# A change to a kernel

A Trainium2 kernel in raw Bass. Each change is traced through the code before it is run; then its result is given, and at the end why.

## The inputs

From the reference program:

~~~python
kernel_name = 'mk_lm_tower_d1_tok_ids1024_r4_3bb9a3'
~~~

The reference program's inputs, by name, type and shape:

~~~text
x: int32 [8, 256]
L0_tok_emb: float32 [7500, 256]
L0_tok_attn_w: float32 [4, 4, 256, 256]
L0_tok_attn_b: float32 [4, 4, 256]
L0_tok_ln_a: float32 [4, 2, 256]
L0_tok_ln_b: float32 [4, 2, 256]
L0_tok_w1: float32 [4, 256, 1024]
L0_tok_b1: float32 [4, 1024]
L0_tok_w2: float32 [4, 1024, 256]
L0_tok_b2: float32 [4, 256]
L0_tok_norm_a: float32 [256]
L0_tok_norm_b: float32 [256]
L0_attn_gamma: float32 [256]
L0_attn_w_qkv: float32 [256, 3072]
L0_attn_w_out: float32 [1024, 256]
L0_attn_pm_k: float32 [16, 16, 64]
L0_attn_pm_v: float32 [16, 16, 64]
L0_ffn_gate_w: float32 [256, 16]
L0_ffn_gate_b: float32 [16]
L0_ffn_ew1: float32 [16, 256, 512]
L0_ffn_ew3: float32 [16, 256, 512]
L0_ffn_ew2: float32 [16, 512, 256]
L0_ffn_sw1: float32 [2, 256, 512]
L0_ffn_sw3: float32 [2, 256, 512]
L0_ffn_sw2: float32 [2, 512, 256]
~~~

## The kernel

This version passes the check below. Parts that the changes do not touch are left out, as marked.

~~~python
import concourse.bass as bass
from concourse import mybir
from contextlib import ExitStack
import numpy as np
F32 = mybir.dt.float32
I32 = mybir.dt.int32
U32 = mybir.dt.uint32
ALU = mybir.AluOpType
ACT = mybir.ActivationFunctionType
AX = mybir.AxisListType
P = 128
B, S, D = 8, 256, 256
NT = S // P
KD = D // P
PAIRS = B // 2
L, H, DK, F, V = 4, 16, 16, 1024, 7500
FT = F // P
TOK_EPS = 1e-6
HEADS2, DH2, PM = 16, 64, 16
INNER = HEADS2 * DH2
# ... lines 21 to 23 left out
E, TOPK, HID, SHARED = 16, 2, 512, 2
N = B * S
CAP = -(-(N * TOPK * 5) // (E * 4))
HT = HID // P
NEG = float(np.finfo(np.float32).min)
C_LNA, C_LNB, C_BQ, C_BK, C_B1, COLS = 0, 4, 8, 10, 12, 20
R_BV, R_BO, R_B2 = 0, 1, 2
BANKS = 4
class Tally:
# ... lines 33 to 40 left out
    def wait(self, eng, n=None, t=None):
        base = self.base if t is None else t * self.per
        eng.wait_ge(self.sem, base + self.credit + (self.n if n is None else n))
    def whole(self):
        assert self.n == self.per, (self.sem, self.n, self.per)
def embed_and_encoder(nc, io, h, wqkv, wout, s_w2):
    ctx = ExitStack()
    with ctx:
        sb = lambda name, shape, dt=F32: ctx.enter_context(nc.sbuf_tensor(name, shape, dt))
        pb = lambda name, shape: ctx.enter_context(nc.psum_tensor(name, shape, F32))
# ... lines 51 to 53 left out
        rows = [sb(f"rows{i}", [P, 3, D]) for i in range(2)]
        wqkvo = [w[:, 0:2048].rearrange("p (t k n) -> p t k n", t=4, k=KD) for w in weights]
        w1 = [w[:, 2048:4096].rearrange("p (k n) -> p k n", k=KD) for w in weights]
        w2 = [w[:, 4096:6144].rearrange("p (k n) -> p k n", k=FT) for w in weights]
        ident = sb("ident", [P, P])
        qmask = sb("qmask", [P, 2])
        half = sb("half", [P, NT])
        idx = sb("idx", [P, B * NT], I32)
        idxf = sb("idxf", [P, B * NT])
        idxn = sb("idxn", [P, B * NT])
        idxu = sb("idxu", [P, B * NT], U32)
        pe_sb = sb("pe_sb", [P, NT, D])
# ... lines 66 to 68 left out
        den = [sb(f"den{a}", [P, NT]) for a in range(2)]
        rstd = [sb(f"rstd{a}", [P, NT]) for a in range(2)]
        yn = [sb(f"yn{a}", [P, NT, D]) for a in range(2)]
# ... lines 72 to 84 stand in the diff
        bank = [pb(f"bank{i}", [P, 512]) for i in range(BANKS)]
        ptp = [pb(f"ptp{i}", [P, 2, NT, P]) for i in range(2)]
# ... lines 87 to 94 stand in the diff
        place = {u: (i % BANKS, i // BANKS) for i, u in enumerate(order)}
        s_const = sem("s_const")
        s_idx = sem("s_idx")
        s_gather = sem("s_gather")
        s_h = sem("s_h")
        s_w = [sem(f"s_w{i}") for i in range(2)]
# ... lines 101 to 109 stand in the diff
        def acquire(pe, t, u):
            b, use = place[u]
            pe.wait_ge(s_free[b], t * USES + use + 1)
# ... lines 113 to 119 left out
        def release(ins, u):
            ins.then_inc(s_free[place[u][0]], 1)
        def evacuated(eng, t, u):
            b, use = place[u]
            eng.wait_ge(s_free[b], t * USES + use + 2)
# ... lines 125 to 131 left out
        def _(sp):
            sp.dma_start(idx[:], io["idx"]).then_inc(s_idx, 16)
            sp.dma_start(pe_sb[:], io["pe"]).then_inc(s_const, 16)
            sp.dma_start(ident[:], io["ident"]).then_inc(s_const, 16)
            sp.dma_start(qmask[:], io["qmask"]).then_inc(s_const, 16)
            for l in range(L):
                if l >= 2:
                    sp.wait_ge(sems["dve_step"], FIRST + names["dve_step"] * (l - 1) * PAIRS)
                sp.dma_start(weights[l % 2][:], io["wtok"][l]).then_inc(s_w[l % 2], 16)
                sp.dma_start(cols[l % 2][:], io["cols"][l]).then_inc(s_w[l % 2], 16)
                sp.dma_start(rows[l % 2][:], io["rows"][l].partition_broadcast(P)).then_inc(s_w[l % 2], 16)
# ... lines 143 to 145 left out
        def _(pool):
            nc.gpsimd.memset(half[:], 0.5).then_inc(sems["sd_ready"], 1)
# ... lines 148 to 151 left out
            pool.wait_ge(sems["sd_ready"], 1)
            T = tallies()
            for l2, lp, p, t in turns(pool):
                for k in range(4):
                    a = k % 2
                    T["var_ready"].wait(pool, k + 1, t)
                    nc.gpsimd.tensor_tensor(sd[a][:], mv[a][:, :, 1], half[:], ALU.pow).then_inc(sems["sd_ready"], 1)
        @block.tensor
        def _(pe):
            pe.wait_ge(s_const, 48)
            for l2, lp, p, t in turns(pe):
# ... lines 163 to 165 left out
                wq, wk, wv, wo = (wqkvo[lp][:, i] for i in range(4))
                def transposed(a, name, src, ready, n):
                    g = acquire(pe, t, (a, name, 0))
                    T[ready].wait(pe, n)
                    for k in range(KD):
                        for i in range(NT):
                            last = pe.transpose(g[:, k * S + i * P:k * S + i * P + P],
                                                src[:, i, k * P:(k + 1) * P], ident[:])
                    filled(last, (a, name, 0))
# ... lines 175 to 188 left out
                def scores(grp):
# ... lines 190 to 193 left out
                    qt, c = (grp % 4) // 2, grp % 2
# ... lines 195 to 204 left out
                def turn_probs(u):
                    a, i = divmod(u, 16)
                    if u >= 2:
                        T["pt_dve" if u % 2 == 0 else "pt_act"].wait(pe, u // 2)
                    evacuated(pe, t, (a, "S", i))
                    for x in range(2):
                        for kb in range(NT):
                            last = pe.transpose(ptp[u % 2][:, x, kb, :], probs[u % 8][:, x, kb * P:(kb + 1) * P], ident[:])
                    last.then_inc(sems["pt_full"], 1)
                def pv(u):
                    a, i = divmod(u, 16)
                    if i == 0:
                        evacuated(pe, t, (a, "v", 0))
# ... lines 218 to 229 stand in the diff
                    evacuated(pe, t, (a, "y2T", 0))
                    for i in range(4):
                        u = (a, "w1", i)
                        g = acquire(pe, t, u)
                        for m in range(2):
                            f = 2 * i + m
                            for k in range(KD):
                                last = pe.matmul(g[:, m * S:(m + 1) * S], w1[lp][:, k, f * P:(f + 1) * P],
                                                 yT[a][:, k, :], start=(k == 0), stop=(k == KD - 1))
                        filled(last, u)
                def ffn_down(a):
                    for i in range(4):
                        evacuated(pe, t, (a, "w1", i))
                    token_major(a, "w2", aT[a], w2[lp], FT)
                if True:
                    transposed(0, "yT", yn[0], "yn_ready", 1)
                    transposed(1, "yT", yn[1], "yn_ready", 2)
                    pe.wait_ge(s_w[lp], l2 * (16 * NLOAD) + 16 * NLOAD)
                    for a in range(2):
                        evacuated(pe, t, (a, "yT", 0))
                        feature_major(a, "q", wq)
                        feature_major(a, "k", wk)
                        token_major(a, "v", yT[a], wv, KD)
                    for grp in range(9):
# ... lines 254 to 262 stand in the diff
                                u = 4 * (grp - 1) + j
                                turn_probs(u)
                                if u >= 2:
# ... lines 266 to 275 stand in the diff
                    ffn_up(1)
                    ffn_down(1)
        @block.scalar
        def _(act):
            for l2, lp, p, t in turns(act):
# ... lines 281 to 283 left out
                def y_out(a, name, ln):
                    u = (a, name, 0)
                    g = take(act, t, u)
                    for k in range(KD):
                        last = nc.scalar.activation(yT[a][:, k, :], g[:, k * S:(k + 1) * S], ACT.Identity,
                                                    scale=cols[lp][:, C_LNA + 2 * ln + k:C_LNA + 2 * ln + k + 1],
                                                    bias=cols[lp][:, C_LNB + 2 * ln + k:C_LNB + 2 * ln + k + 1])
                    release(last, u)
                def exps(u):
                    a, i = divmod(u, 16)
                    un = (a, "S", i)
                    T["max_ready"].wait(act, u + 1)
                    g = bank[place[un][0]]
                    qt, c, j = i // 8, (i // 4) % 2, i % 4
                    for x in range(2):
                        col = qt * H + 8 * c + 2 * j + x
                        last = nc.scalar.activation(probs[u % 8][:, x, :], g[:, x * S:(x + 1) * S], ACT.Exp,
                                                    bias=nmax[a][:, col:col + 1], accum_out=rsum[a][:, col:col + 1])
                    release(last, un)
# ... lines 303 to 312 stand in the diff
                    for m in range(2):
                        f = 2 * i + m
                        last = nc.scalar.activation(aT[a][:, f, :], g[:, m * S:(m + 1) * S], ACT.Relu,
                                                    bias=cols[lp][:, C_B1 + f:C_B1 + f + 1])
                    release(last, u)
                if True:
                    act.wait_ge(s_w[lp], l2 * (16 * NLOAD) + 16 * NLOAD)
                    y_out(0, "yT", 0)
                    y_out(1, "yT", 0)
                    for a in range(2):
                        u = (a, "k", 0)
                        g = take(act, t, u)
                        for m in range(KD):
                            last = nc.scalar.activation(kT[a][:, m, :], g[:, m * S:(m + 1) * S], ACT.Identity,
                                                        bias=cols[lp][:, C_BK + m:C_BK + m + 1])
                        release(last, u)
                    for grp in range(9):
                        for j in range(4):
# ... lines 331 to 343 stand in the diff
        @block.vector
        def _(dve):
# ... lines 346 to 348 left out
            step = sems["dve_step"]
            nc.vector.tensor_copy(idxf[:], idx[:]).then_inc(step, 1)
            dve.wait_ge(step, 1)
            nc.vector.tensor_scalar(idxn[:], idxf[:], 0.0, float(V), ALU.is_lt, ALU.mult).then_inc(step, 1)
            dve.wait_ge(step, 2)
            nc.vector.tensor_tensor(idxf[:], idxf[:], idxn[:], ALU.add).then_inc(step, 1)
            dve.wait_ge(step, 3)
            nc.vector.tensor_scalar(idxn[:], idxf[:], 0.0, float(V - 1), ALU.max, ALU.min).then_inc(step, 1)
# ... lines 357 to 362 stand in the diff
            for l2, lp, p, t in turns(dve):
                T = tallies()
                for x in T.values():
                    x.turn(t)
                T["dve_step"].credit = FIRST
                chain = T["dve_step"]
                def link(ins):
                    chain.up(ins)
                def after():
                    chain.wait(dve)
# ... lines 373 to 375 left out
                def stats_of(a):
# ... lines 377 to 383 left out
                    last.then_inc(sems["var_ready"], 1)
                def normalise(a, k):
                    T["sd_ready"].credit = 1
                    T["sd_ready"].wait(dve, k)
# ... lines 388 to 391 left out
                    for i in range(NT):
                        last = nc.vector.tensor_scalar(yn[a][:, i, :], h[:, 2 * p + a, i, :], mv[a][:, i, 0:1],
                                                       rstd[a][:, i:i + 1], ALU.subtract, ALU.mult)
                    last.then_inc(sems["yn_ready"], 1)
                def q_out(a):
                    u = (a, "q", 0)
                    g = take(dve, t, u)
                    for odd in range(2):
                        for m in range(KD):
                            last = nc.vector.tensor_scalar(qm[a][:, odd, m, :], g[:, m * S:(m + 1) * S],
                                                           cols[lp][:, C_BQ + m:C_BQ + m + 1], qmask[:, odd:odd + 1],
                                                           ALU.add, ALU.mult)
                    release(last, u)
# ... lines 405 to 412 stand in the diff
                    g = take(dve, t, (a, "S", i))
                    qt, c, j = i // 8, (i // 4) % 2, i % 4
                    col = qt * H + 8 * c + 2 * j
                    nc.vector.tensor_reduce(nmax[a][:, col:col + 2], g[:].rearrange("p (x s) -> p x s", x=2),
                                            AX.X, ALU.max, negate=True).then_inc(sems["max_ready"], 1)
# ... lines 418 to 432 stand in the diff
                    ins = nc.vector.tensor_tensor(h[:, 2 * p + a], h[:, 2 * p + a], g[:].rearrange("p (i d) -> p i d", i=NT), ALU.add)
                    release(ins, u)
                    evacuated(dve, t, u)
                    return nc.vector.tensor_tensor(h[:, 2 * p + a], h[:, 2 * p + a],
                                                   rows[lp][:, row:row + 1, :].to_broadcast((P, NT, D)), ALU.add)
                def relu(a, i):
                    u = (a, "w1", i)
                    g = take(dve, t, u)
                    for m in range(2):
                        f = 2 * i + m
                        last = nc.vector.tensor_scalar(aT[a][:, f, :], g[:, m * S:(m + 1) * S],
                                                       cols[lp][:, C_B1 + f:C_B1 + f + 1], 0.0, ALU.add, ALU.max)
                    release(last, u)
                if True:
                    dve.wait_ge(s_w[lp], l2 * (16 * NLOAD) + 16 * NLOAD)
# ... lines 448 to 454 left out
                    for grp in range(9):
                        for j in range(4):
                            if grp < 8:
# ... lines 458 to 465 stand in the diff
                    o_norm(1)
                    relu(0, 2)
                    relu(0, 3)
                    link(residual(1, "wo", R_BO))
                    stats_of(1)
                    normalise(1, 4)
                    link(residual(0, "w2", R_B2))
                    relu(1, 2)
                    relu(1, 3)
                    link(residual(1, "w2", R_B2))
                    chain.whole()
def windowed_attention(nc, io, h, wqkv, wout, s_w2):
    ctx = ExitStack()
    with ctx:
        sb = lambda name, shape, dt=F32: ctx.enter_context(nc.sbuf_tensor(name, shape, dt))
        pb = lambda name, shape: ctx.enter_context(nc.psum_tensor(name, shape, F32))
        sem = lambda name: ctx.enter_context(nc.semaphore(name))
        ident = sb("w_ident", [P, P])
# ... lines 484 to 487 left out
        pmv = sb("pmv", [PM, INNER])
# ... lines 489 to 496 left out
        yn = [sb(f"w_yn{a}", [P, NT, D]) for a in range(2)]
# ... lines 498 to 500 left out
        v = [sb(f"w_v{a}", [P, NT, INNER]) for a in range(2)]
        nmax = [sb(f"w_nmax{a}", [P, NT * HEADS2]) for a in range(2)]
        rsum = [sb(f"w_rsum{a}", [P, NT * HEADS2]) for a in range(2)]
# ... lines 504 to 510 stand in the diff
        ptp = [pb(f"w_ptp{i}", [P, 2, 2, P]) for i in range(2)]
        ops = [pb(f"w_ops{i}", [P, 512]) for i in range(2)]
        order = [(a, "yT", 0) for a in (0, 1)]
        order += [(a, n, i) for a in (0, 1) for n in "qkv" for i in range(4)]
        for g in range(8):
# ... lines 516 to 524 stand in the diff
        s_const = sem("w_const")
# ... lines 526 to 532 stand in the diff
        def tallies(t):
            T = {n: Tally(sems[n], per) for n, per in names.items()}
            for x in T.values():
# ... lines 536 to 547 left out
        def release(ins, u):
            ins.then_inc(s_free[place[u][0]], 1)
        def evacuated(eng, t, u):
            b, use = place[u]
            eng.wait_ge(s_free[b], t * USES + use + 2)
# ... lines 553 to 559 left out
        def _(pool):
            nc.gpsimd.memset(expo[:, 0, :], 0.5).then_inc(sems["sd_ready"], 1)
            nc.gpsimd.memset(expo[:, 1, :], -0.5).then_inc(sems["sd_ready"], 1)
            pool.wait_ge(sems["sd_ready"], 2)
            with pool.Fori(0, PAIRS) as t:
                T = tallies(t)
                for k in range(4):
                    a = k % 2
                    T["var_ready"].wait(pool, k + 1)
                    if k < 2:
                        ins = nc.gpsimd.tensor_tensor(sd[a][:], mv[a][:, :, 1], expo[:, 0, :], ALU.pow)
                    else:
                        ins = nc.gpsimd.tensor_tensor(sd2[a][:], den[a][:], expo[:, 1, :], ALU.pow)
                    ins.then_inc(sems["sd_ready"], 1)
        @block.tensor
        def _(pe):
            pe.wait_ge(s_const, 16 * NCONST)
            pe.wait_ge(s_w2, 32)
            with pe.Fori(0, PAIRS) as t:
                T = tallies(t)
                def y_T(a):
                    u = (a, "yT", 0)
                    g = acquire(pe, t, u)
                    T["yn_ready"].wait(pe, 1 + a)
# ... lines 584 to 621 left out
                def turn_probs(u):
                    a, i = divmod(u, 16)
                    if u >= 2:
                        T["pt_dve" if u % 2 == 0 else "pt_act"].wait(pe, u // 2)
                    evacuated(pe, t, (a, "S", i))
                    for x in range(2):
                        pe.transpose(ptp[u % 2][0:PM, x, 1, :], probs[u % 8][:, x, 0:PM], ident[:])
                        last = pe.transpose(ptp[u % 2][:, x, 0, :], probs[u % 8][:, x, PM:KEYS2], ident[:])
                    last.then_inc(sems["pt_full"], 1)
                def pv(u):
# ... lines 632 to 661 stand in the diff
                                             start=(k == 0), stop=(k == CT - 1))
                    filled(last, u)
                y_T(0)
                y_T(1)
                project(0)
                project(1)
                for grp in range(9):
                    if grp < 8:
# ... lines 670 to 677 stand in the diff
                            turn_probs(u)
                            if u >= 2:
# ... lines 680 to 687 stand in the diff
            act.wait_ge(s_const, 16 * NCONST)
            with act.Fori(0, PAIRS) as t:
                T = tallies(t)
                def y_out(a):
                    u = (a, "yT", 0)
                    g = take(act, t, u)
                    for k in range(KD):
                        last = nc.scalar.activation(yT[a][:, k, :], g[:, k * S:(k + 1) * S], ACT.Copy, scale=gamma[:, k:k + 1])
                    release(last, u)
                def exps(u):
                    a, i = divmod(u, 16)
                    un = (a, "S", i)
                    T["max_ready"].wait(act, u + 1)
# ... lines 701 to 705 left out
                                                    bias=nmax[a][:, col:col + 1], accum_out=rsum[a][:, col:col + 1])
                    release(last, un)
                def copy_pt(u):
# ... lines 709 to 720 stand in the diff
                    for i in range(4):
                        u = (a, "q", i)
                        g = take(act, t, u)
                        release(nc.scalar.activation(qT[a][:, 2 * i:2 * i + 2, :], g[:].rearrange("p (x s) -> p x s", x=2),
                                                     ACT.Copy, scale=float(DH2 ** -0.5)), u)
                    for i in range(2):
                        u = (a, "v", 2 * i)
                        g = take(act, t, u)
                        release(nc.scalar.activation(v[a][:, i, 0:512], g[:], ACT.Copy), u)
                for grp in range(9):
# ... lines 731 to 742 stand in the diff
                nc.vector.memset(scratch[:, i:i + 1], 0.0).then_inc(s_free[i], 1)
            dve.wait_ge(s_const, 16 * NCONST)
            for a in range(2):
                last = nc.vector.tensor_copy(kT[a][:, :, 0, 0:PM], pmk[:, :, 0, :])
                last = nc.vector.tensor_copy(kT[a][:, :, 1, 0:PM], pmk[:, :, 0, :])
            last.then_inc(sems["dve_step"], 1)
            with dve.Fori(0, PAIRS) as t:
                T = tallies(t)
                chain = T["dve_step"]
                chain.credit = FIRST
                T["sd_ready"].credit = 2
                def link(ins):
                    chain.up(ins)
                def after():
                    chain.wait(dve)
# ... lines 758 to 769 left out
                def encoder_norm(a):
                    T["sd_ready"].wait(dve, 1 + a)
# ... lines 772 to 783 left out
                def norms(a):
# ... lines 785 to 788 left out
                    nc.vector.tensor_tensor(den[a][:], den[a][:], mv2[a][:, :, 1], ALU.add).then_inc(sems["var_ready"], 1)
                def normalise(a):
                    T["sd_ready"].wait(dve, 3 + a)
                    for i in range(NT):
                        last = nc.vector.tensor_scalar(yn[a][:, i, :], h[:, 2 * t + a, i, :], mv2[a][:, i, 0:1],
                                                       sd2[a][:, i:i + 1], ALU.subtract, ALU.mult)
                    last.then_inc(sems["yn_ready"], 1)
                def mask_scores(u):
                    a, i = divmod(u, 16)
                    g = take(dve, t, (a, "S", i))
                    gv = g[:, 0:2 * KEYS2].rearrange("p (x s) -> p x s", x=2)
                    link(nc.vector.tensor_tensor(gv, gv, mask[:].to_broadcast((P, 2, KEYS2)), ALU.add))
                def row_max(u):
# ... lines 802 to 805 left out
                    nc.vector.tensor_reduce(nmax[a][:, base:base + 3:2], g[:, 0:2 * KEYS2].rearrange("p (x s) -> p x s", x=2),
                                            AX.X, ALU.max, negate=True).then_inc(sems["max_ready"], 1)
                def copy_pt(u):
# ... lines 809 to 824 stand in the diff
                    release(nc.vector.tensor_tensor(h[:, 2 * t + a], h[:, 2 * t + a], g[:].rearrange("p (i d) -> p i d", i=NT), ALU.add), u)
                for a in range(2):
                    stats_of(a, mv).then_inc(sems["var_ready"], 1)
# ... lines 828 to 833 left out
                for a in range(2):
                    for i in range(4):
                        u = (a, "k", i)
                        g = take(dve, t, u)
                        release(nc.vector.tensor_copy(kT[a][:, 2 * i:2 * i + 2, :, PM:],
                                                      g[:].rearrange("p (x w s) -> p x w s", x=2, w=2)), u)
                    for i in range(2):
                        u = (a, "v", 2 * i + 1)
                        g = take(dve, t, u)
                        release(nc.vector.tensor_copy(v[a][:, i, 512:], g[:]), u)
                for grp in range(9):
                    for j in range(4):
                        if grp < 8:
                            mask_scores(4 * grp + j)
                            row_max(4 * grp + j)
                        if grp >= 1 and j % 2:
# ... lines 850 to 855 stand in the diff
                residual(1)
                chain.whole()
class Ring:
    def __init__(self, banks, full, free, order):
        assert len(order) % len(banks) == 0
        self.banks, self.full, self.free = banks, full, free
        self.uses = len(order) // len(banks)
        self.place = {u: (i % len(banks), i // len(banks)) for i, u in enumerate(order)}
# ... lines 864 to 873 left out
    def release(self, ins, u):
        ins.then_inc(self.free[self.place[u][0]], 1)
    def evacuated(self, eng, t, u):
        b, use = self.place[u]
        eng.wait_ge(self.free[b], t * self.uses + use + 2)
# ... lines 879 to 885 left out
def mixture(nc, io, h):
# ... lines 887 to 889 left out
    with ExitStack() as ctx:
        sb = lambda name, shape, dt=F32: ctx.enter_context(nc.sbuf_tensor(name, shape, dt))
        x_all = sb("x_all", [P, T16, D])
        ident = sb("m_ident", [P, P])
# ... lines 894 to 907 left out
def gate(nc, io, h, x_all, xT, ident, zeros, XS, YS, s_zero, shared, s_shared, keys, pick, wsel):
    ctx = ExitStack()
    T16 = B * NT
    with ctx:
        sb = lambda name, shape, dt=F32: ctx.enter_context(nc.sbuf_tensor(name, shape, dt))
# ... lines 913 to 938 left out
        PER, FIRST = 8, 0
        block = ctx.enter_context(nc.Block())
        @block.sync
        def _(sp):
            sp.dma_start(ident[:], io["ident"]).then_inc(s_const, 16)
# ... lines 944 to 980 left out
        def _(act):
            with act.Fori(0, PAIRS) as t:
                for a in range(2):
                    g = ring.take(act, t, (a, "xT"))
                    gv = g[:].rearrange("p (k s) -> p k s", k=KD)
# ... lines 986 to 990 left out
        def _(dve):
# ... lines 992 to 994 left out
            with dve.Fori(0, PAIRS) as t:
# ... lines 996 to 1005 left out
                for a in range(2):
# ... lines 1007 to 1015 left out
                    nc.vector.tensor_scalar(ve[a][:], mv[a][:, :, 1], LN_EPS, None, ALU.add).then_inc(s_var, 1)
# ... lines 1017 to 1058 left out
def shared_and_slots(nc, io, h, xT, ident, shared, s_shared, keys, pick, slot_u):
# ... lines 1060 to 1062 left out
    with ctx:
        sb = lambda name, shape, dt=F32: ctx.enter_context(nc.sbuf_tensor(name, shape, dt))
        sem = lambda name: ctx.enter_context(nc.semaphore(name))
        same = sb("same", [P, P])
        before = sb("before", [P, P])
# ... lines 1068 to 1088 left out
        w1 = [shared[:, e, 0:KD * HID].rearrange("p (k n) -> p k n", k=KD) for e in range(SHARED)]
        w3 = [shared[:, e, KD * HID:2 * KD * HID].rearrange("p (k n) -> p k n", k=KD) for e in range(SHARED)]
        w2 = [shared[:, e, 2 * KD * HID:].rearrange("p (k n) -> p k n", k=HT) for e in range(SHARED)]
# ... lines 1092 to 1097 left out
        UP = SHARED * HT
        order = [(a, "up", i) for a in (0, 1) for i in range(UP)] + [(0, "down", 0), (1, "down", 0)]
        ring = Ring(banks, [sem(f"s_full{i}") for i in range(NB)], [sem(f"s_free{i}") for i in range(NB)], order)
# ... lines 1101 to 1110 left out
        def _(pe):
# ... lines 1112 to 1117 left out
            with pe.Fori(0, PAIRS) as t:
                step = 0
                for a in range(2):
                    for i in range(UP):
# ... lines 1122 to 1130 left out
                        if i % 2:
                            step += 1
                            pe.wait_ge(s_cnt, t * PER_TURN + step)
# ... lines 1134 to 1166 left out
        def _(dve):
# ... lines 1168 to 1179 left out
            FIRST = do.n
            LINKS = 3
            with dve.Fori(0, PAIRS) as t:
                step = 0
                for a in range(2):
                    for i in range(UP):
# ... lines 1186 to 1189 left out
                        if i % 2:
# ... lines 1191 to 1193 left out
                            dve.wait_ge(s_tot, t * PER_TURN + step)
                            nc.vector.tensor_scalar(passed[:], sps[:, 0:1], float(CAP) - 0.5, -1.0, ALU.is_gt, ALU.mult).then_inc(s_step, 1)
# ... lines 1196 to 1210 left out
            nc.vector.tensor_scalar(gt[:], kT[:], found[:].bitcast(F32), None, ALU.is_gt, ALU.add, accum_out=cnt[:]).then_inc(s_tail, 1)
# ... lines 1212 to 1235 left out
            nc.vector.tensor_scalar(slots[:], run[:], float(E * CAP), None, ALU.add).then_inc(s_tail, 1)
# ... lines 1237 to 1242 left out
def experts(nc, io, h, x_all, ident, XS, YS, s_zero, wsel, slot_u):
    ctx = ExitStack()
    T16 = B * NT
    RT = -(-CAP // P)
    ROWS = [min(P, CAP - i * P) for i in range(RT)]
    FULL = CAP // P
    with ctx:
        sb = lambda name, shape, dt=F32: ctx.enter_context(nc.sbuf_tensor(name, shape, dt))
        sem = lambda name: ctx.enter_context(nc.semaphore(name))
        we = [sb(f"we{a}", [P, 6 * HID]) for a in range(2)]
        w1 = [w[:, 0:KD * HID].rearrange("p (k n) -> p k n", k=KD) for w in we]
        w3 = [w[:, KD * HID:2 * KD * HID].rearrange("p (k n) -> p k n", k=KD) for w in we]
        w2 = [w[:, 2 * KD * HID:].rearrange("p (k n) -> p k n", k=HT) for w in we]
        rows = [sb(f"xrows{a}", [P, RT, D]) for a in range(2)]
# ... lines 1257 to 1264 left out
        order = [(a, "xT", k) for a in (0, 1) for k in range(KD)]
        order += [(a, "up", i) for a in (0, 1) for i in range(2 * HT)]
        order += [(a, "down", i) for a in (0, 1) for i in range(2)]
        ring = Ring(banks, [sem(f"e_full{i}") for i in range(NB)], [sem(f"e_free{i}") for i in range(NB)], order)
# ... lines 1269 to 1271 left out
        s_back = [sem(f"e_back{s}") for s in range(B)]
        block = ctx.enter_context(nc.Block())
        @block.sync
        def _(sp):
            def load(e, a):
                sp.dma_start(we[a][:], io["experts"][e].rearrange("e p n -> p (e n)")).then_inc(s_we[a], 16)
                src = XS.rearrange("(e r) d -> e r d", e=E)[e]
                sp.dma_start(rows[a][:, 0:FULL, :], src[:, 0:FULL * P, :].rearrange("e (i p) d -> p (e i) d", p=P)).then_inc(s_rows[a], 16)
                sp.dma_start(rows[a][0:ROWS[-1], FULL, :], src[:, FULL * P:, :].rearrange("e r d -> (e r) d")).then_inc(s_rows[a], 16)
# ... lines 1281 to 1334 left out
        def _(act):
# ... lines 1336 to 1357 left out
            act.wait_ge(s_out, 16 * B)
# ... lines 1359 to 1394 left out
        sb = lambda name, shape: ctx.enter_context(nc.sbuf_tensor(name, shape, F32))
# ... lines 1396 to 1403 left out
def layout(x):
# ... lines 1405 to 1410 left out
    aw, w1, w2 = cut(g["L0_tok_attn_w"]), cut(g["L0_tok_w1"]), cut(g["L0_tok_w2"])
# ... lines 1412 to 1459 left out
~~~

## The check

Each version is built for the chip and then run in the instruction-level simulator with its race detector on. The run must end, and the outputs must be finite and agree with the reference within bounds. A version can fail by a data race, a semaphore race, a deadlock, NaN or inf, wrong values, a read of memory that it has not written, or a refusal by the build. The simulator fills memory that was never written with NaN and refuses most reads of bytes that still belong to an earlier tile.

## Change 1, to the kernel above

~~~diff
--- before.py
+++ after.py
@@ -72,13 +72,14 @@
         yT = [sb(f"yT{a}", [P, KD, S]) for a in range(2)]
         qm = [sb(f"qm{a}", [P, 2, KD, S]) for a in range(2)]
         kT = [sb(f"kT{a}", [P, KD, S]) for a in range(2)]
-        v = [sb(f"v{a}", [P, NT, D]) for a in range(2)]
+        v = [sb(f"v{a}", [P, NT, H // 2, 2, 2 * DK]) for a in range(2)]
         nmax = [sb(f"nmax{a}", [P, NT * H]) for a in range(2)]
         rsum = [sb(f"rsum{a}", [P, NT * H]) for a in range(2)]
         rinv = [sb(f"rinv{a}", [P, NT * H]) for a in range(2)]
         probs = [sb(f"probs{i}", [P, 2, S]) for i in range(8)]
         pts = [sb(f"pts{i}", [P, 2, NT, P]) for i in range(4)]
-        o = [sb(f"o{a}", [P, NT, D]) for a in range(2)]
+        rb = [sb(f"rb{a}", [P, NT, H, DK]) for a in range(2)]
+        rT = [sb(f"rT{a}", [P, KD, S]) for a in range(2)]
         oT = [sb(f"oT{a}", [P, KD, S]) for a in range(2)]
         aT = [sb(f"aT{a}", [P, FT, S]) for a in range(2)]
         scratch = sb("scratch", [P, BANKS + 1])
@@ -87,8 +88,8 @@
         ops = [pb(f"ops{a}", [P, 512]) for a in range(2)]
         order = ([(a, "yT", 0) for a in (0, 1)] + [(a, n, 0) for a in (0, 1) for n in "qkv"]
                  + [(u // 16, "S", u % 16) for u in range(32)]
-                 + [(0, "oT", 0), (0, "wo", 0), (0, "y2T", 0)] + [(0, "w1", i) for i in range(4)]
-                 + [(1, "oT", 0), (1, "wo", 0), (0, "w2", 0), (1, "y2T", 0)]
+                 + [(0, "rT", 0), (0, "wo", 0), (1, "rT", 0), (0, "y2T", 0)] + [(0, "w1", i) for i in range(4)]
+                 + [(1, "wo", 0), (0, "w2", 0), (1, "y2T", 0)]
                  + [(1, "w1", i) for i in range(4)] + [(1, "w2", 0)])
         USES = len(order) // BANKS
         assert len(order) % BANKS == 0
@@ -101,9 +102,9 @@
         s_full = [sem(f"s_full{i}") for i in range(BANKS)]
         s_free = [sem(f"s_free{i}") for i in range(BANKS)]
         NLOAD = 3
-        FIRST = 4 + B
+        FIRST = 4 + 2 + B
         names = dict(yn_ready=4, max_ready=32, pt_full=32, pt_act=16, pt_dve=16, o_full=2,
-                     o_ready=2, var_ready=4, sd_ready=4, dve_step=26)
+                     rb_ready=2, oT_ready=2, var_ready=4, sd_ready=4, dve_step=26)
         sems = {n: sem(n) for n in names}
         def tallies():
             return {n: Tally(sems[n], per) for n, per in names.items()}
@@ -218,12 +219,11 @@
                     if u >= 30:
                         T["pt_dve" if u % 2 == 0 else "pt_act"].wait(pe, u // 2 + 1)
                     qt, c, j = i // 8, (i // 4) % 2, i % 4
+                    out = ops[a][32 * j:32 * j + 32, c * S + qt * P:c * S + (qt + 1) * P]
                     for x in range(2):
-                        hd = 8 * c + 2 * j + x
                         for kb in range(NT):
-                            last = pe.matmul(ops[a][:, (qt * H + hd) * DK:(qt * H + hd + 1) * DK],
-                                             pts[u % 4][:, x, kb, :], v[a][:, kb, hd * DK:(hd + 1) * DK],
-                                             start=(kb == 0), stop=(kb == NT - 1))
+                            last = pe.matmul(out, v[a][:, kb, 4 * c + j, x, :], pts[u % 4][:, x, kb, :],
+                                             start=(x == 0 and kb == 0), stop=(x == 1 and kb == NT - 1))
                     if i == 15:
                         last.then_inc(sems["o_full"], 1)
                 def ffn_up(a):
@@ -254,9 +254,9 @@
                         if grp < 8:
                             scores(grp)
                         if grp == 7:
-                            transposed(0, "oT", o[0], "o_ready", 1)
+                            transposed(0, "rT", rb[0][:].rearrange("p i n d -> p i (n d)"), "rb_ready", 1)
                         if grp == 8:
-                            evacuated(pe, t, (0, "oT", 0))
+                            T["oT_ready"].wait(pe, 1)
                             token_major(0, "wo", oT[0], wo, KD)
                         if grp >= 1:
                             for j in range(4):
@@ -266,10 +266,10 @@
                                     pv(u - 2)
                     pv(30)
                     pv(31)
+                    transposed(1, "rT", rb[1][:].rearrange("p i n d -> p i (n d)"), "rb_ready", 2)
                     transposed(0, "y2T", yn[0], "yn_ready", 3)
                     ffn_up(0)
-                    transposed(1, "oT", o[1], "o_ready", 2)
-                    evacuated(pe, t, (1, "oT", 0))
+                    T["oT_ready"].wait(pe, 2)
                     token_major(1, "wo", oT[1], wo, KD)
                     ffn_down(0)
                     transposed(1, "y2T", yn[1], "yn_ready", 4)
@@ -303,10 +303,10 @@
                 def copy_pt(u):
                     T["pt_full"].wait(act, u + 1)
                     nc.scalar.activation(pts[u % 4][:], ptp[u % 2][:], ACT.Copy).then_inc(sems["pt_act"], 1)
-                def o_out(a):
-                    u = (a, "oT", 0)
+                def r_out(a):
+                    u = (a, "rT", 0)
                     g = take(act, t, u)
-                    release(nc.scalar.activation(oT[a][:], g[:], ACT.Copy), u)
+                    release(nc.scalar.activation(rT[a][:], g[:], ACT.Copy), u)
                 def relu(a, i):
                     u = (a, "w1", i)
                     g = take(act, t, u)
@@ -331,13 +331,13 @@
                             if grp < 8:
                                 exps(4 * grp + j)
                             if grp == 7 and j == 1:
-                                o_out(0)
+                                r_out(0)
                             if grp >= 1 and j % 2:
                                 copy_pt(4 * (grp - 1) + j)
+                    r_out(1)
                     y_out(0, "y2T", 1)
                     relu(0, 0)
                     relu(0, 1)
-                    o_out(1)
                     y_out(1, "y2T", 1)
                     relu(1, 0)
                     relu(1, 1)
@@ -357,6 +357,8 @@
             dve.wait_ge(step, 4)
             nc.vector.tensor_copy(idxu[:], idxn[:]).then_inc(s_idx, 1)
             dve.wait_ge(s_const, 48)
+            for a in range(2):
+                nc.vector.memset(v[a][:], 0.0).then_inc(step, 1)
             for s in range(B):
                 dve.wait_ge(s_gather, 16 * NT * B)
                 nc.vector.tensor_tensor(h[:, s], h[:, s], pe_sb[:], ALU.add).then_inc(step, 1)
@@ -405,8 +407,12 @@
                 def v_out(a):
                     u = (a, "v", 0)
                     g = take(dve, t, u)
-                    last = nc.vector.tensor_tensor(v[a][:], g[:].rearrange("p (i d) -> p i d", i=NT),
-                                                   rows[lp][:, R_BV:R_BV + 1, :].to_broadcast((P, NT, D)), ALU.add)
+                    gv = g[:].rearrange("p (i n x d) -> p i n x d", i=NT, x=2, d=DK)
+                    bv = rows[lp][:, R_BV, :].rearrange("p (n x d) -> p n x d", x=2, d=DK)
+                    for i in range(NT):
+                        for x in range(2):
+                            last = nc.vector.tensor_tensor(v[a][:, i, :, x, x * DK:(x + 1) * DK], gv[:, i, :, x, :],
+                                                           bv[:, :, x, :], ALU.add)
                     release(last, u)
                 def row_max(u):
                     a, i = divmod(u, 16)
@@ -418,15 +424,17 @@
                 def copy_pt(u):
                     T["pt_full"].wait(dve, u + 1)
                     nc.vector.tensor_copy(pts[u % 4][:], ptp[u % 2][:]).then_inc(sems["pt_dve"], 1)
-                def o_norm(a):
+                def recips(a):
                     evacuated(dve, t, (a, "S", 15))
                     link(nc.vector.reciprocal(rinv[a][:], rsum[a][:]))
                     after()
+                    nc.vector.tensor_copy(rb[a][:], rinv[a][:].rearrange("p (i n x) -> p i n x", i=NT, x=1)
+                                          .to_broadcast((P, NT, H, DK))).then_inc(sems["rb_ready"], 1)
+                def o_norm(a):
+                    evacuated(dve, t, (a, "rT", 0))
                     T["o_full"].wait(dve, a + 1)
-                    nc.vector.tensor_tensor(o[a][:].rearrange("p i (n d) -> p (i n) d", d=DK),
-                                            ops[a][:].rearrange("p (n d) -> p n d", d=DK),
-                                            rinv[a][:].rearrange("p (n x) -> p n x", x=1).to_broadcast((P, NT * H, DK)),
-                                            ALU.mult).then_inc(sems["o_ready"], 1)
+                    nc.vector.tensor_tensor(oT[a][:].rearrange("p k s -> p (k s)"), ops[a][:],
+                                            rT[a][:].rearrange("p k s -> p (k s)"), ALU.mult).then_inc(sems["oT_ready"], 1)
                 def residual(a, name, row):
                     u = (a, name, 0)
                     g = take(dve, t, u)
@@ -458,8 +466,11 @@
                                 row_max(4 * grp + j)
                             if grp >= 1 and j % 2:
                                 copy_pt(4 * (grp - 1) + j - 1)
-                        if grp == 6:
+                        if grp == 5:
+                            recips(0)
+                        if grp == 7:
                             o_norm(0)
+                    recips(1)
                     link(residual(0, "wo", R_BO))
                     stats_of(0)
                     normalise(0, 3)
@@ -504,7 +515,8 @@
         rinv = [sb(f"w_rinv{a}", [P, NT * HEADS2]) for a in range(2)]
         probs = [sb(f"w_probs{i}", [P, 2, KEYS2]) for i in range(8)]
         pts = [sb(f"w_pts{i}", [P, 2, 2, P]) for i in range(4)]
-        o = [sb(f"w_o{i}", [P, INNER // 2]) for i in range(2)]
+        rb = [sb(f"w_rb{i}", [P, 8, DH2]) for i in range(2)]
+        rT = [sb(f"w_rT{i}", [P, 4, P]) for i in range(2)]
         oT = [sb(f"w_oT{a}", [P, CT, S]) for a in range(2)]
         scratch = sb("w_scratch", [P, BANKS + 1])
         bank = [pb(f"w_bank{i}", [P, 512]) for i in range(BANKS)]
@@ -516,9 +528,9 @@
             order += [(g // 4, "S", 4 * (g % 4) + j) for j in range(4)]
             if g == 7:
                 order += [(0, "wo", 0)]
-            if g >= 3:
-                order += [((g - 3) // 4, "oT", (g - 3) % 4)]
-        order += [(1, "oT", 1), (1, "oT", 2), (1, "oT", 3), (1, "wo", 0)]
+            if g >= 2:
+                order += [((g - 2) // 4, "rT", (g - 2) % 4)]
+        order += [(1, "rT", 2), (1, "rT", 3), (1, "wo", 0)]
         USES = len(order) // BANKS
         assert len(order) % BANKS == 0
         place = {u: (i % BANKS, i // BANKS) for i, u in enumerate(order)}
@@ -526,7 +538,7 @@
         s_full = [sem(f"w_full{i}") for i in range(BANKS)]
         s_free = [sem(f"w_free{i}") for i in range(BANKS)]
         names = dict(yn_ready=2, max_ready=32, pt_full=32, pt_act=16, pt_dve=16, o_full=8,
-                     o_ready=8, var_ready=4, sd_ready=4, dve_step=66)
+                     rb_ready=8, oT_ready=8, var_ready=4, sd_ready=4, dve_step=66)
         sems = {n: sem("w_" + n) for n in names}
         FIRST = 1
         NCONST = 6
@@ -632,30 +644,30 @@
                     a, i = divmod(u, 16)
                     grp = u // 4
                     if u % 4 == 0 and grp >= 2:
-                        T["o_ready"].wait(pe, grp - 1)
+                        T["oT_ready"].wait(pe, grp - 1)
                     if u >= 30:
                         T["pt_dve" if u % 2 == 0 else "pt_act"].wait(pe, u // 2 + 1)
                     w, j = (grp % 4) // 2, u % 4
                     for x in range(2):
                         hl = 4 * (j // 2) + 2 * x + j % 2
                         hd = 8 * (grp % 2) + hl
-                        out = ops[grp % 2][:, hl * DH2:(hl + 1) * DH2]
-                        pe.matmul(out, pts[u % 4][:, x, 0, :], v[a][:, w, hd * DH2:(hd + 1) * DH2], start=True, stop=False)
-                        last = pe.matmul(out, pts[u % 4][0:PM, x, 1, :], pmv[:, hd * DH2:(hd + 1) * DH2], start=False, stop=True)
+                        m = hl // 2
+                        out = ops[grp % 2][64 * (j % 2):64 * (j % 2) + 64, m * P:(m + 1) * P]
+                        pe.matmul(out, v[a][:, w, hd * DH2:(hd + 1) * DH2], pts[u % 4][:, x, 0, :], start=True, stop=False)
+                        last = pe.matmul(out, pmv[:, hd * DH2:(hd + 1) * DH2], pts[u % 4][0:PM, x, 1, :], start=False, stop=True)
                     if j == 3:
                         last.then_inc(sems["o_full"], 1)
-                def o_T(grp):
-                    u = (grp // 4, "oT", grp % 4)
+                def r_T(grp):
+                    u = (grp // 4, "rT", grp % 4)
                     g = acquire(pe, t, u)
-                    T["o_ready"].wait(pe, grp + 1)
+                    T["rb_ready"].wait(pe, grp + 1)
                     for m in range(4):
-                        last = pe.transpose(g[:, m * P:(m + 1) * P], o[grp % 2][:, m * P:(m + 1) * P], ident[:])
+                        last = pe.transpose(g[:, m * P:(m + 1) * P], rb[grp % 2][:, 2 * m:2 * m + 2, :], ident[:])
                     filled(last, u)
                 def project_out(a):
                     u = (a, "wo", 0)
                     g = acquire(pe, t, u)
-                    for i in range(4):
-                        evacuated(pe, t, (a, "oT", i))
+                    T["oT_ready"].wait(pe, 4 * (a + 1))
                     for i in range(NT):
                         for k in range(CT):
                             last = pe.matmul(g[:, i * D:(i + 1) * D], oT[a][:, k, i * P:(i + 1) * P], wout[:, k, :],
@@ -670,8 +682,8 @@
                         scores(grp)
                     if grp == 7:
                         project_out(0)
-                    if grp >= 3:
-                        o_T(grp - 3)
+                    if grp >= 2:
+                        r_T(grp - 2)
                     if grp >= 1:
                         for j in range(4):
                             u = 4 * (grp - 1) + j
@@ -680,8 +692,7 @@
                                 pv(u - 2)
                 pv(30)
                 pv(31)
-                o_T(6)
-                o_T(7)
+                r_T(7)
                 project_out(1)
         @block.scalar
         def _(act):
@@ -709,12 +720,10 @@
                     T["pt_full"].wait(act, u + 1)
                     nc.scalar.activation(pts[u % 4][0:PM, :, 1, :], ptp[u % 2][0:PM, :, 1, :], ACT.Copy)
                     nc.scalar.activation(pts[u % 4][:, :, 0, :], ptp[u % 2][:, :, 0, :], ACT.Copy).then_inc(sems["pt_act"], 1)
-                def o_out(grp):
-                    a, w, half = grp // 4, (grp % 4) // 2, grp % 2
-                    u = (a, "oT", grp % 4)
+                def r_out(grp):
+                    u = (grp // 4, "rT", grp % 4)
                     g = take(act, t, u)
-                    release(nc.scalar.activation(oT[a][:, 4 * half:4 * half + 4, w * P:(w + 1) * P],
-                                                 g[:].rearrange("p (m s) -> p m s", m=4), ACT.Copy), u)
+                    release(nc.scalar.activation(rT[grp % 2][:], g[:].rearrange("p (m s) -> p m s", m=4), ACT.Copy), u)
                 y_out(0)
                 y_out(1)
                 for a in range(2):
@@ -731,12 +740,11 @@
                     for j in range(4):
                         if grp < 8:
                             exps(4 * grp + j)
-                        if grp >= 3 and j == 1:
-                            o_out(grp - 3)
+                        if grp >= 2 and j == 0:
+                            r_out(grp - 2)
                         if grp >= 1 and j % 2:
                             copy_pt(4 * (grp - 1) + j)
-                o_out(6)
-                o_out(7)
+                r_out(7)
         @block.vector
         def _(dve):
             for i in range(BANKS):
@@ -809,16 +817,20 @@
                     T["pt_full"].wait(dve, u + 1)
                     nc.vector.tensor_copy(pts[u % 4][0:PM, :, 1, :], ptp[u % 2][0:PM, :, 1, :])
                     nc.vector.tensor_copy(pts[u % 4][:, :, 0, :], ptp[u % 2][:, :, 0, :]).then_inc(sems["pt_dve"], 1)
-                def o_norm(grp):
+                def recips(grp):
                     a, i = grp // 4, grp % 4
                     evacuated(dve, t, (a, "S", 4 * i + 3))
                     link(nc.vector.reciprocal(rinv[a][:, 8 * i:8 * i + 8], rsum[a][:, 8 * i:8 * i + 8]))
                     after()
+                    nc.vector.tensor_copy(rb[grp % 2][:], rinv[a][:, 8 * i:8 * i + 8].rearrange("p (n x) -> p n x", x=1)
+                                          .to_broadcast((P, 8, DH2))).then_inc(sems["rb_ready"], 1)
+                def o_norm(grp):
+                    a, w, half = grp // 4, (grp % 4) // 2, grp % 2
+                    evacuated(dve, t, (a, "rT", grp % 4))
                     T["o_full"].wait(dve, grp + 1)
-                    nc.vector.tensor_tensor(o[grp % 2][:].rearrange("p (n d) -> p n d", d=DH2),
-                                            ops[grp % 2][:].rearrange("p (n d) -> p n d", d=DH2),
-                                            rinv[a][:, 8 * i:8 * i + 8].rearrange("p (n x) -> p n x", x=1).to_broadcast((P, 8, DH2)),
-                                            ALU.mult).then_inc(sems["o_ready"], 1)
+                    nc.vector.tensor_tensor(oT[a][:, 4 * half:4 * half + 4, w * P:(w + 1) * P],
+                                            ops[grp % 2][:].rearrange("p (m s) -> p m s", m=4), rT[grp % 2][:],
+                                            ALU.mult).then_inc(sems["oT_ready"], 1)
                 def residual(a):
                     u = (a, "wo", 0)
                     g = take(dve, t, u)
@@ -850,6 +862,8 @@
                             copy_pt(4 * (grp - 1) + j - 1)
                     if grp >= 2:
                         o_norm(grp - 2)
+                    if grp >= 1:
+                        recips(grp - 1)
                     if grp == 7:
                         residual(0)
                 o_norm(7)
~~~

### Trace

**Step 1. The hunks in order.**
- Encoder buffers: `v` becomes `[P, NT, 8, 2, 32]`. `o` is replaced by `rb` and `rT`, per image.
- Encoder `order`: `oT` units become `rT`, and (1,"rT",0) moves ahead of (0,"y2T",0).
- Semaphores: `FIRST = 4 + 2 + B`. `o_ready` gives way to `rb_ready=2` and `oT_ready=2`.
- Encoder `pv`: operands are swapped and the output goes to 32 partitions of `ops[a]`.
- Encoder PE and ACT: `transposed(.., "rT", ..)`, waits on `oT_ready`, and `r_out`, with `r_out(1)` moved up.
- Encoder DVE: two memsets of `v`, a four-part `v_out`, and `o_norm` split into `recips` and `o_norm`.
- Window buffers: `o` is replaced by `rb` and `rT`.
- Window `order`: `rT` enters from g = 2 instead of `oT` from g = 3.
- Window PE: `pv` is swapped; `r_T` runs from grp 2; `project_out` waits on `oT_ready`.
- Window ACT: `r_out(grp - 2)` at `j == 0`, where `o_out(grp - 3)` stood at `j == 1`.
- Window DVE: `recips` and `o_norm` split.

**Step 2. Encoder `v`: are the padded halves written before PE reads them?** `nc.vector.memset(v[a][:], 0.0).then_inc(step, 1)` runs twice before the turns. `v_out` writes only `v[a][:, i, :, x, x * DK:(x + 1) * DK]`, so the other 16 columns of each 32 stay zero. Each input has shape [P, 8, 16] and only `gv` is in PSUM, which is legal for VectorE. The step count is 4 + 2 + 8 = 14 = `FIRST`. PE reads after `evacuated(pe, t, (a, "v", 0))`, signalled on the last of four VectorE instructions of a strict FIFO queue.

**Step 3. Encoder `pv` values and accumulation.** For j = 3, c = 1, qt = 1, `out` is partitions 96..127, columns 384..511. Stationary is [128, 32] and moving is [128, 128]. Four matmuls form one group: start at x = 0, kb = 0 and stop at x = 1, kb = 1. Partition 32j + 16x + d holds head 8c + 2j + x, since the zero columns add nothing to the other head. Does a `start` damage a finished group in the same quadrant? The Trainium skill's PSUM page says that flag clears bits, not data, over bank × quadrant. Groups follow one another and use different columns, so finished sums survive.

**Step 4. Encoder ring.** The order has 8 + 32 + 4 + 4 + 3 + 4 + 1 = 56 entries, so `USES` is 14. (0,"rT",0) has index 40, bank 0, whose previous occupant is index 36, S of u = 28. ACT runs `exps(28)` at grp 7, j = 0, and `r_out(0)` at j = 1, so the bank is free in time. (0,"wo",0) is index 41, after u = 29. (1,"rT",0) is index 42, after u = 30, already released when PE reaches it. PE issues rT0, wo0, rT1, y2T0, as listed.

**Step 5. Encoder cross-waits.** PE at grp 8 waits for `oT_ready` 1. `o_norm(0)` runs after DVE's grp 7 and needs rT0 evacuated (ACT grp 7, j = 1) and `o_full` 1, from pv(15) issued at u = 17. Both come earlier. `recips(1)` needs only exps(31) and precedes `residual(0, ..)`; PE reaches rT1 after pv(31), and `r_out(1)` stands before `y_out(0, "y2T", 1)`. `o_norm(1)` precedes the `oT_ready` 2 wait without needing wo1. `link` counts are unchanged, one per `recips` where `o_norm` had one. No cycle is found here.

**Step 6. Window `pv` layout.** j = 3, x = 1: hl = 4 + 2 + 1 = 7, m = 3, output partitions 64..127, columns 384..511. Feature 7 × 64 + d falls in chunk 3, partition 64 + d, matching `rT` and `oT`. The K = 128 matmul starts and the K = 16 matmul adds directly after it, so the sum is right. `transpose` of `rb[grp % 2][:, 2 * m:2 * m + 2, :]` has a [P, 2, 64] input of 128 contiguous elements; the Trainium skill does not say how the builder treats that shape.

**Step 7. Window ring indices.** Two yT and 24 q, k, v entries precede index 26. g = 0: S 26..29. g = 1: 30..33. g = 2: 34..37, rT0 at 38. g = 3: 39..42, rT1 at 43. g = 4: 44..47, 48. g = 5: 49..52, 53. g = 6: 54..57, 58. g = 7: S 59..62, wo0 at 63, rT5 at 64. Then rT6 65, rT7 66, wo1 67: 68 entries, 17 uses.

**Step 8. Does ACT's `j == 0` placement fit the bank each rT takes?** With `place` = (i % 4, i // 4), a unit takes the bank of index i − 4.
- grp 2: rT0 (38) follows index 34, u = 8. ACT runs `exps(8)` at j = 0, then `r_out(0)`. It closes.
- grp 5: rT3 (53) follows 49, u = 20, also j = 0. It closes.
- grp 7: rT5 (64) follows index 60, because wo0 shifted it by one. Index 60 is the second S of g = 7, u = 29, bank 0, use 15.

u = 29 is released by `release(last, un)` in `exps(29)`, which ACT issues at j = 1.

**Step 9. Following grp 7.** ACT at j = 0 performs `exps(28)`, then `if grp >= 2 and j == 0: r_out(grp - 2)`, that is `r_out(5)`: `g = take(act, t, u)` waits for rT5 to be filled. PE performs scores(7), then `project_out(0)`. Its bank, index 63, follows 59 (u = 28), which is free, and `oT_ready` 4 came from DVE grp 5. Then comes `r_T(5)`: `acquire` on bank 0, use 16, needs uses 0 to 15 released, so it needs `exps(29)`. ACT cannot reach `exps(29)` before `r_out(5)` passes, and the ACT queue is FIFO.

Could another engine release u = 29? DVE's `mask_scores` uses `link`, and `row_max` raises `max_ready`; the printed release is in `exps`. The window's `acquire` body is left out, but its `evacuated` with `use + 2` and the one-per-bank initial increment fix the same count as the encoder's. The former code had `j == 1`, after `exps(29)`; its oT at g = 7 was also one place behind wo0. The wait cycle is real.

**Step 10. Remaining places.** `rb[grp % 2]` is rewritten only after `o_norm` of the earlier group waited for its rT evacuation. `rT[grp % 2]` is refilled behind `rb_ready`, later in DVE order than its last reader. `pv` of group G waits for `oT_ready` G − 1 before reusing `ops`. SBUF growth is 8 KiB in the encoder, against a printed total near 186 KiB of about 208. No race shows.

**Step 11. Weighing.** The encoder should complete. In window attention's first turn, ACT should wait in `r_out(5)` for PE while PE's `r_T(5)` waits for the bank that `exps(29)` frees. That holds on every schedule and precedes any output. The [P, 2, 64] transpose operand is only a possible refusal. The forecast is a deadlock.

Verdict before the run: it deadlocks (chance of passing: 4 in 100).

### Result

The version deadlocked.

~~~text
DeadlockException: Deadlock detected!
simulate(): machine quiescent with 10 timeline(s) still parked — deadlock:
  Core 0: PE waits for ACT, ACT waits for PE.
  The program has branches, so an instruction said to be still to come may never run.
  Core 0: PE is stuck at I-3547 (RegisterAlu, just before kernel.py:665): w_free0 (Sem131) is 16 and must be >= 17. ACT I-3705 (Activation, kernel.py:706) adds 1 on each pass of its loop, and ACT is stuck in that loop at I-3951; 16 more instructions would add to it.
  Core 0: ACT is stuck at I-3951 (Activation, kernel.py:726): w_full0 (Sem127) is 16 and must be >= 17. PE I-2984 (Matmult, kernel.py:598) adds 1 on each pass of its loop, and PE is stuck in that loop at I-3547; 16 more instructions would add to it.
  Core 0: SP is stuck at I-4589 (EventSemaphore, just before kernel.py:957): barrier_Pool_Activation_PE_DVE_SP_release (Sem97) is 0 and must be >= 1. PL I-4592 (EventSemaphore, just before kernel.py:968) would add 4, but comes 12 instructions after I-2947, where PL is stuck; 3 more instructions would add to it.
  Core 0: DVE is stuck at I-4511 (Ten
~~~

## Trying a fix

Steps 8 and 9 found this: PE's `w_free0` 16 of 17 is `r_T(5)` lacking `exps(29)`; ACT's `w_full0` 16 of 17 is `r_out(5)`. The DVE line is cut. A repair must put `exps(29)` first; `j == 1` does so and keeps the bank order.

~~~diff
--- before.py
+++ after.py
@@ -741,5 +741,5 @@
                         if grp < 8:
                             exps(4 * grp + j)
-                        if grp >= 2 and j == 0:
+                        if grp >= 2 and j == 1:
                             r_out(grp - 2)
                         if grp >= 1 and j % 2:
~~~

At grp 7, ACT now issues `exps(29)` before `r_out(5)`, so bank 0 is released and `r_T(5)` can fill it. In the other groups the second exponential needs only scores that PE issues before `r_T`, and `copy_pt` still follows `r_out`. Counts, bank uses and buffer sizes stay as they are. The remaining risk is a race or wrong values later in window attention, which the deadlock hid; the printed waits and head layout show neither. Chance of passing: 88 in 100.

The patched version passed the check.

The run confirms that `j == 1` cures the fault; the patched version was not run on a chip. It gives up the slot at `j == 0`, not the group gained. "A repair must" is too strong: listing rT5 before wo0 in `order`, with `r_T` before `project_out(0)` in PE, would by the code also do, untested. "Needs only scores" is false: `T["max_ready"].wait(act, u + 1)` needs DVE's `row_max` too.

## Why change 1 failed

The rule comes from the code: a consumer must not wait for a bank's next filling before it has released the bank's previous use. The kernel before the change had the same one-place shift behind wo0, protected by its `j == 1`.

A chip would hang too: the Trainium skill gives ScalarE a strict FIFO queue, and the cycle lies in the kernel's own semaphores.

The trace in hindsight. The forecast of a deadlock was right, by the right cause. Steps 7 to 9 decided it, and their counts hold.

Step 9 took the window's `acquire` from left-out lines; the reported threshold of 17 confirms it. Step 10's "near 186 KiB" rests on declarations not all printed; the build accepted the space.

The first run reached grp 7 of window attention, so the encoder finished in the simulator (Step 5), and the [P, 2, 64] transpose operand left open in Step 6 was built and executed. The patched version keeps that operand and passed, which also bears out Step 10's finding of no race, as far as the simulator checks it.

To carry over. When a consumer's call is moved earlier in an in-order queue that also releases ring banks, find for every trip, above all one shifted by an extra unit, the previous holder of that bank and of each bank that the producer must acquire before it, and check that no release of theirs stands behind the moved wait or needs it.
